# A change to a kernel

A Trainium2 kernel in Tile for eight cores. Each change is traced through the code before it is run; then its result is given, and at the end why.

## The reference

~~~python
import numpy as np
import jax
import jax.numpy as jnp
def _softmax(x, axis=-1):
    return jax.nn.softmax(x, axis=axis)
def _gelu(x):
    return jax.nn.gelu(x, approximate=True)
def _silu(x):
    return jax.nn.silu(x)
def _sigmoid(x):
    return jax.nn.sigmoid(x)
def _layernorm(x, axis=-1, eps=1e-05):
    m = jnp.mean(x, axis=axis, keepdims=True)
    v = jnp.var(x, axis=axis, keepdims=True)
    return (x - m) / jnp.sqrt(v + eps)
def _scatter_add(tgt, idx, src, axis=0):
    return tgt.at[idx].add(src)
def _segment_sum(src, seg, n):
    return jax.ops.segment_sum(src, seg, n)
kernel_name = 'mk_seq_postln_d1_jaxref_r4_eefe30'
def setup_float32(seed: int=0):
    np.random.seed(seed)
    _w = jnp.asarray
    def _L0_attn_setup():
        import jax, jax.numpy as jnp
        import numpy as np
        D_MODEL = 512
        NUM_HEADS = 16
        HEAD_DIM = D_MODEL // NUM_HEADS
        LAYER_IDX = 0
        NUM_LAYERS = 13
        REINIT_LAMBDA = 0.8
        def _heads(t, B, S):
            return t.reshape(B, S, NUM_HEADS, HEAD_DIM).transpose(0, 2, 1, 3)
        key = jax.random.key(0)
        ks = jax.random.split(key, 8)
        B, S = (2, 512)
        x = jax.random.normal(ks[0], (B, S, D_MODEL), dtype=jnp.float32)
        init = 1.0 / np.sqrt(D_MODEL)
        def w(k):
            return jax.random.uniform(k, (D_MODEL, D_MODEL), dtype=jnp.float32, minval=-init, maxval=init)
        lam_init = REINIT_LAMBDA * ((LAYER_IDX + 1) / NUM_LAYERS)
        return {'x': x, 'q1_w': w(ks[1]), 'k1_w': w(ks[2]), 'q2_w': w(ks[3]), 'k2_w': w(ks[4]), 'v_w': w(ks[5]), 'o_w': w(ks[6]), 'lambda_param': jnp.full((NUM_HEADS,), lam_init, dtype=jnp.float32)}
    _L0_attn_in = _L0_attn_setup()
    def _L0_ffn_setup():
        import jax, jax.numpy as jnp
        import numpy as np
        D_MODEL = 512
        HIDDEN = int(2 * D_MODEL * 4 / 3)
        def ternary_quant(w):
            s = jnp.mean(jnp.abs(w))
            q = jnp.clip(jnp.round(w / s), -1.0, 1.0) * s
            return w + jax.lax.stop_gradient(q - w)
        key = jax.random.key(0)
        k0, k1, k2, k3 = jax.random.split(key, 4)
        x = jax.random.normal(k0, (4, 1024, D_MODEL), dtype=jnp.float32)
        std_in = 1.0 / np.sqrt(D_MODEL)
        std_h = 1.0 / np.sqrt(HIDDEN)
        w1 = jax.random.uniform(k1, (HIDDEN, D_MODEL), jnp.float32, -std_in, std_in)
        w3 = jax.random.uniform(k2, (HIDDEN, D_MODEL), jnp.float32, -std_in, std_in)
        w2 = jax.random.uniform(k3, (D_MODEL, HIDDEN), jnp.float32, -std_h, std_h)
        return {'x': x, 'w1': w1, 'w3': w3, 'w2': w2}
    _L0_ffn_in = _L0_ffn_setup()
    _d = {'L0_attn_x': _L0_attn_in['x'], 'L0_attn_q1_w': _L0_attn_in['q1_w'], 'L0_attn_k1_w': _L0_attn_in['k1_w'], 'L0_attn_q2_w': _L0_attn_in['q2_w'], 'L0_attn_k2_w': _L0_attn_in['k2_w'], 'L0_attn_v_w': _L0_attn_in['v_w'], 'L0_attn_o_w': _L0_attn_in['o_w'], 'L0_attn_lambda_param': _L0_attn_in['lambda_param'], 'L0_ffn_w1': _L0_ffn_in['w1'], 'L0_ffn_w3': _L0_ffn_in['w3'], 'L0_ffn_w2': _L0_ffn_in['w2']}
    _x0 = _d['L0_attn_x']
    _d['L0_attn_x'] = jax.random.normal(jax.random.fold_in(jax.random.key(0), 1), (2, 1024, 512), dtype=_x0.dtype)
    del _x0
    return _d
def reference_float32(L0_attn_x, L0_attn_q1_w, L0_attn_k1_w, L0_attn_q2_w, L0_attn_k2_w, L0_attn_v_w, L0_attn_o_w, L0_attn_lambda_param, L0_ffn_w1, L0_ffn_w3, L0_ffn_w2):
    def _L0_attn_ref(x, q1_w, k1_w, q2_w, k2_w, v_w, o_w, lambda_param):
        import jax, jax.numpy as jnp
        import numpy as np
        D_MODEL = 512
        NUM_HEADS = 16
        HEAD_DIM = D_MODEL // NUM_HEADS
        LAYER_IDX = 0
        NUM_LAYERS = 13
        REINIT_LAMBDA = 0.8
        def _heads(t, B, S):
            return t.reshape(B, S, NUM_HEADS, HEAD_DIM).transpose(0, 2, 1, 3)
        B, S, _ = x.shape
        q1 = _heads(x @ q1_w.T, B, S)
        k1 = _heads(x @ k1_w.T, B, S)
        q2 = _heads(x @ q2_w.T, B, S)
        k2 = _heads(x @ k2_w.T, B, S)
        v = _heads(x @ v_w.T, B, S)
        scale = jnp.sqrt(jnp.float32(HEAD_DIM))
        attn1 = jax.nn.softmax(jnp.einsum('bhqd,bhkd->bhqk', q1, k1) / scale, axis=-1)
        attn2 = jax.nn.softmax(jnp.einsum('bhqd,bhkd->bhqk', q2, k2) / scale, axis=-1)
        lam = lambda_param.reshape(1, NUM_HEADS, 1, 1)
        out = jnp.einsum('bhqk,bhkd->bhqd', attn1 - lam * attn2, v)
        out = out.transpose(0, 2, 1, 3).reshape(B, S, D_MODEL)
        return out @ o_w.T
    def _L0_ffn_ref(x, w1, w3, w2):
        import jax, jax.numpy as jnp
        import numpy as np
        D_MODEL = 512
        HIDDEN = int(2 * D_MODEL * 4 / 3)
        def ternary_quant(w):
            s = jnp.mean(jnp.abs(w))
            q = jnp.clip(jnp.round(w / s), -1.0, 1.0) * s
            return w + jax.lax.stop_gradient(q - w)
        w1q = ternary_quant(w1)
        w3q = ternary_quant(w3)
        w2q = ternary_quant(w2)
        h1 = jnp.einsum('bsd,hd->bsh', x, w1q)
        h3 = jnp.einsum('bsd,hd->bsh', x, w3q)
        g = jax.nn.silu(h1) * h3
        return jnp.einsum('bsh,dh->bsd', g, w2q)
    x = L0_attn_x
    x = _layernorm(x + _L0_attn_ref(x, L0_attn_q1_w, L0_attn_k1_w, L0_attn_q2_w, L0_attn_k2_w, L0_attn_v_w, L0_attn_o_w, L0_attn_lambda_param), axis=-1)
    x = _layernorm(x + _L0_ffn_ref(x, L0_ffn_w1, L0_ffn_w3, L0_ffn_w2), axis=-1)
    return x
_drawn_inputs = setup_float32
def setup_float32(seed=0):
    import zlib
    import numpy as np
    out = dict(_drawn_inputs(seed))
    spreads = {'L0_attn_lambda_param': (0.0615384615957737, 0.6)}
    factors = {'L0_attn_q1_w': 8.0,
     'L0_attn_k1_w': 7.967,
     'L0_attn_q2_w': 8.0,
     'L0_attn_k2_w': 8.0,
     'L0_attn_v_w': 4.791,
     'L0_attn_o_w': 4.723}
    for name, (base, spread) in spreads.items():
        noise = np.random.default_rng([zlib.crc32(name.encode()), seed]).standard_normal(out[name].shape)
        drawn = base * np.exp(spread * noise) if base else spread * noise
        out[name] = jnp.asarray(drawn.astype(out[name].dtype))
    for name, factor in factors.items():
        out[name] = (out[name] * factor).astype(out[name].dtype)
    return out
def setup_inputs():
    return {k: jnp.asarray(v).astype(jnp.bfloat16) for k, v in setup_float32(0).items()}
def reference(**inputs):
    out = reference_float32(**{k: v.astype(jnp.float32) for k, v in inputs.items()})
    return jax.tree.map(lambda v: v.astype(jnp.bfloat16), out)
~~~

## The kernel

This version passes the check below.

~~~python
import math
from concourse import mybir
from concourse.masks import make_identity
from concourse.kernels.custom_comms.mesh import (
    tile_mesh_allgather_device,
    tile_mesh_alltoall_device,
)
F32 = mybir.dt.float32
BF = mybir.dt.bfloat16
F16 = mybir.dt.float16
I32 = mybir.dt.int32
U16 = mybir.dt.uint16
ACT = mybir.ActivationFunctionType
ALU = mybir.AluOpType
AX = mybir.AxisListType
GROUPS = [list(range(8))]
ALL = ("core_a", "core_b", "hbm")
EPS = 1e-5
SCALE = 32.0 ** -0.5
SHIFT = 271.0
PROBE = 0.85
NW = 1365 * 512
HT = 11
W13 = HT * 128
W2 = HT * 64
WTOT = W13 + W2 + 512
R_LO = math.exp(-78.0)
R_HI = math.exp(74.0)
def input_shard_spec():
    return {
        "L0_attn_x": (None, ALL, None),
        "L0_attn_q1_w": (ALL, None),
        "L0_attn_k1_w": (ALL, None),
        "L0_attn_q2_w": (ALL, None),
        "L0_attn_k2_w": (ALL, None),
        "L0_attn_v_w": (ALL, None),
        "L0_attn_o_w": (None, ("core_a", "core_b")),
        "L0_attn_lambda_param": (ALL,),
        "L0_ffn_w1": (None, ALL),
        "L0_ffn_w3": (None, ALL),
        "L0_ffn_w2": (ALL, None),
    }
def kernel(tc, ins, outs):
    nc = tc.nc
    x = ins["L0_attn_x"]
    out = outs[0]
    ET = mybir.EngineType
    with (
        tc.sbuf_pool(name="const", bufs=1) as cp,
        tc.sbuf_pool(name="work", bufs=2) as wp,
        tc.sbuf_pool(name="pbuf", bufs=6) as pp,
        tc.psum_pool(name="psS", bufs=2) as psS,
        tc.psum_pool(name="psA", bufs=1) as psA,
        tc.psum_pool(name="psG", bufs=2) as psG,
        tc.manual_schedule(engines={ET.PE, ET.Activation, ET.DVE}),
    ):
        def step(pe=0.0, act=0.0, dve=0.0, banks=0, hold=-1, need=0, dep=False, free=False, delay=0.0):
            return dict(
                pe=pe, act=act, dve=dve, banks=banks, hold=hold, need=need, dep=dep, free=free,
                delay=delay,
            )
        def bank(shape, dt=F32, name="g"):
            return psG.tile(shape, dt, tag="g", name=name)
        def allgather(dst, src):
            tile_mesh_allgather_device(
                tc, dst, src, "R p f -> S p R f", replica_groups=GROUPS
            )
        ident = cp.tile([128, 128], BF, name="ident")
        make_identity(nc, ident[:])
        x_sb = cp.tile([128, 2, 512], BF, name="x_sb")
        nc.sync.dma_start(out=x_sb[:, 0, :], in_=x[0, :, :])
        wq = cp.tile([128, 512], BF, name="wq")
        wk = cp.tile([128, 512], BF, name="wk")
        wv = cp.tile([64, 512], BF, name="wv")
        for w, names in ((wk, ("k1", "k2")), (wq, ("q1", "q2"))):
            for s, nm in enumerate(names):
                (nc.scalar if w is wk else nc.sync).dma_start(
                    out=w[64 * s : 64 * s + 64, :], in_=ins[f"L0_attn_{nm}_w"][:, :]
                )
        nc.sync.dma_start(out=x_sb[:, 1, :], in_=x[1, :, :])
        nc.scalar.dma_start(out=wv[:], in_=ins["L0_attn_v_w"][:, :])
        w13 = cp.tile([128, HT, 128], BF, name="w13")
        w2n = cp.tile([64, HT * 128], BF, name="w2n")
        won = cp.tile([128, 4, 128], BF, name="won")
        WqT = cp.tile([128, 4, 128], BF, name="WqT")
        WkT = cp.tile([128, 4, 128], BF, name="WkT")
        WvT = cp.tile([128, 4, 64], BF, name="WvT")
        warm = cp.tile([1, 1], F32, name="warm")
        nc.vector.memset(warm[:], 0.0)
        nc.scalar.activation(out=warm[:], in_=warm[:], func=ACT.Exp)
        dense = cp.tile([128, 512], BF, name="dense")
        nc.vector.memset(dense[:], 0.0)
        def keep_warm(ps, n):
            for _ in range(n):
                nc.tensor.matmul(out=ps, lhsT=dense[:, 0:128], rhs=dense[:], start=True, stop=True)
        def transposed(dst, src, n, width):
            pt = bank([128, n, width], BF)
            for t in range(n):
                nc.tensor.transpose(
                    out=pt[:, t, :], in_=src[:, t * 128 : t * 128 + 128], identity=ident[0:width, 0:width]
                )
            nc.vector.tensor_copy(out=dst, in_=pt[:])
        xT = []
        def gather_x(b):
            own = cp.tile([128, 4, 128], BF, name=f"xTo{b}")
            transposed(own[:], x_sb[:, b, :], 4, 128)
            every = cp.tile([128, 8, 512], BF, name=f"xT{b}")
            allgather(every[:], own[:].rearrange("p a b -> p (a b)"))
            xT.append(every)
        gather_x(0)
        transposed(WkT[:], wk[:], 4, 128)
        transposed(WqT[:], wq[:], 4, 128)
        transposed(WvT[:], wv[:], 4, 64)
        wps = psS.tile([128, 2, 512], F32, tag="S", name="S")
        keep_warm(wps[:, 0, :], 8)
        nc.vector.memset(w13[:, :, 0:128:64], 0.0)
        nc.vector.memset(w13[:, HT - 1, :], 0.0)
        nc.vector.memset(w2n[:, 0:1], 0.0)
        nc.vector.memset(w2n[:, 1365:], 0.0)
        nc.vector.memset(won[:, :, 0:1], 0.0)
        for i, nm in ((0, "L0_ffn_w1"), (1, "L0_ffn_w3")):
            w = ins[nm]
            nc.sync.dma_start(
                out=w13[:, 0:10, i * 64 : i * 64 + 64],
                in_=w[0:1280, :].rearrange("(t p) d -> p t d", p=128),
            )
            nc.sync.dma_start(
                out=w13[0:85, 10, i * 64 : i * 64 + 64], in_=w[1280:1365, :]
            )
        nc.sync.dma_start(out=w2n[:, 0:1365], in_=ins["L0_ffn_w2"][:, :])
        nc.sync.dma_start(
            out=won[:], in_=ins["L0_attn_o_w"][:, :].rearrange("(t p) d -> p t d", p=128)
        )
        lam = cp.tile([128, 2], BF, name="lam")
        nc.sync.dma_start(
            out=lam[:], in_=ins["L0_attn_lambda_param"][:].partition_broadcast(128)
        )
        hmask = cp.tile([128, 2], F32, name="hmask")
        kbias = cp.tile([128, 2], F32, name="kbias")
        qbias = cp.tile([128, 2], F32, name="qbias")
        nmask = cp.tile([128, 2], F32, name="nmask")
        for t in (hmask, kbias, qbias, nmask):
            nc.vector.memset(t[:], 0.0)
        for h in range(2):
            for s in range(2):
                own = 64 * s + 32 * h
                aug = 64 * s + 32 - 32 * h
                nc.vector.memset(hmask[own : own + 32, h : h + 1], 1.0)
                nc.vector.memset(kbias[aug : aug + 2, h : h + 1], 1.0)
                nc.vector.memset(qbias[aug : aug + 2, h : h + 1], -SHIFT)
                nc.vector.memset(qbias[aug : aug + 1, h : h + 1], 0.0)
                nc.vector.memset(nmask[aug : aug + 1, h : h + 1], -1.0)
        ident16 = cp.tile([128, 128], F16, name="ident16")
        nc.vector.tensor_copy(out=ident16[:], in_=ident[:])
        eye = cp.tile([128, 32], F16, name="eye")
        for i in range(4):
            r = slice(32 * i, 32 * i + 32)
            nc.vector.tensor_scalar(
                out=eye[r, :], in0=ident[r, r], scalar1=PROBE, scalar2=None, op0=ALU.mult
            )
        mpos = []
        for i in range(5):
            t = cp.tile([128, 4, 128], F16, name=f"mpos{i}")
            nc.vector.memset(t[:], 0.0)
            mpos.append(t)
        maxima = mpos[4]
        neglam = cp.tile([128, 2], F32, name="neglam")
        neghalf = cp.tile([128, 1], F32, name="neghalf")
        nc.vector.memset(neghalf[:], -0.5)
        ones32 = cp.tile([128, 128], F32, name="ones32")
        qT, kT, Vb, probe = {}, {}, {}, {}
        for b in range(2):
            for h in range(2):
                kT[b, h] = cp.tile([128, 1024], F16, name=f"kT{b}{h}")
                qT[b, h] = cp.tile([128, 2, 512], F16, name=f"qT{b}{h}")
            probe[b] = cp.tile([128, 128], F16, name=f"probe{b}")
            Vb[b] = cp.tile([128, 8, 2, 64], BF, name=f"V{b}")
        nc.vector.memset(Vb[0][:, :, :, 32:64], 1.0)
        def new_acc():
            return [psA.tile([128, 512], F32, tag=f"acc{r}", name=f"acc{r}") for r in range(2)]
        def split(dst, src, bias, h, eng):
            if eng is nc.scalar:
                nc.scalar.activation(
                    out=dst, in_=src, func=ACT.Identity, scale=hmask[:, h : h + 1], bias=bias[:, h : h + 1]
                )
            else:
                eng.tensor_scalar(
                    out=dst, in0=src, scalar1=hmask[:, h : h + 1], scalar2=bias[:, h : h + 1],
                    op0=ALU.mult, op1=ALU.add,
                )
        def project(ps, W, b, half, chunks=range(4)):
            xv = xT[b][:].rearrange("p r (c t) -> p r c t", c=4)
            for dc in chunks:
                nc.tensor.matmul(
                    out=ps,
                    lhsT=W[:, dc, :],
                    rhs=xv[:, 4 * half : 4 * half + 4, dc, :],
                    start=dc == 0,
                    stop=dc == 3,
                )
        def keys(b, h, hf):
            return kT[b, h][:, hf * 512 : hf * 512 + 512]
        def extremes(ext, ps, hf):
            nc.vector.tensor_reduce(out=ext[:, 0, hf : hf + 1], in_=ps, axis=AX.X, op=ALU.max)
            nc.vector.tensor_reduce(out=ext[:, 1, hf : hf + 1], in_=ps, axis=AX.X, op=ALU.min)
        def probes(b, lim, keys64):
            for i in range(2):
                nc.vector.tensor_scalar(
                    out=probe[b][:, 32 * i : 32 * i + 32], in0=eye[:], scalar1=lim[:, i : i + 1],
                    scalar2=None, op0=ALU.mult,
                )
            nc.vector.tensor_copy(out=probe[b][:, 64:128], in_=keys64)
        def stand_in(b, qh, heads):
            mp = mpos.pop()
            for h in heads:
                for s in range(2):
                    rows = slice(64 * s + 32 * h, 64 * s + 32 * h + 32)
                    pm = bank([128, 4, 128])
                    for t in range(4):
                        nc.tensor.matmul(
                            out=pm[:, t, :],
                            lhsT=qT[b, h][rows, qh, t * 128 : t * 128 + 128],
                            rhs=probe[b][rows, :],
                            start=True,
                            stop=True,
                        )
                    nc.vector.tensor_reduce(
                        out=mp[:, :, 32 - 32 * h + 64 * s], in_=pm[:], axis=AX.X, op=ALU.max
                    )
                    yield step(pe=0.28, dve=0.6, banks=1, need=1, dep=h == heads[-1] and s == 1)
            pt = bank([128, 4, 128])
            for t in range(4):
                nc.tensor.matmul(
                    out=pt[:, t, :], lhsT=mp[:, t, :], rhs=ident16[:], start=True, stop=True
                )
            for h in heads:
                qv = qT[b, h][:, qh, :]
                nc.vector.scalar_tensor_tensor(
                    out=qv, in0=pt[:].rearrange("p a b -> p (a b)"), scalar=nmask[:, h : h + 1], in1=qv,
                    op0=ALU.mult, op1=ALU.add,
                )
            yield step(pe=0.3, dve=0.6 * len(heads), banks=1)
        def fold(out, src, op):
            t = wp.tile([128, 512], F16, name="fold")
            nc.vector.tensor_tensor(out=t[:], in0=src[:, 0:512], in1=src[:, 512:1024], op=op)
            nc.vector.tensor_tensor(out=t[:, 0:256], in0=t[:, 0:256], in1=t[:, 256:512], op=op)
            nc.vector.tensor_reduce(out=out, in_=t[:, 0:256], axis=AX.X, op=op)
        def proj_k(b):
            raw = wp.tile([128, 1024], F16, name="kraw")
            for hf in range(2):
                ps = bank([128, 512])
                project(ps[:], WkT, b, hf, (0, 1))
                yield step(pe=0.53, banks=1, hold=None)
                project(ps[:], WkT, b, hf, (2, 3))
                nc.vector.tensor_copy(out=raw[:, hf * 512 : hf * 512 + 512], in_=ps[:])
                yield step(pe=0.53, dve=0.6, free=True, need=1)
            for h in range(2):
                split(kT[b, h][:], raw[:], kbias, h, nc.gpsimd)
            lim = wp.tile([128, 2], F32, name="lim")
            fold(lim[:, 0:1], raw, ALU.max)
            yield step(dve=0.9)
            fold(lim[:, 1:2], raw, ALU.min)
            yield step(dve=0.9)
            probes(b, lim, raw[:, 0:64])
            yield step(dve=0.6)
        def proj_q(b, qh):
            ps = bank([128, 512])
            project(ps[:], WqT, b, qh, (0, 1))
            yield step(pe=0.53, banks=1, hold=None)
            project(ps[:], WqT, b, qh, (2, 3))
            raw = wp.tile([128, 512], F16, name="qraw")
            nc.vector.tensor_copy(out=raw[:], in_=ps[:])
            for h in range(2):
                split(qT[b, h][:, qh, :], raw[:], qbias, h, nc.gpsimd)
            yield step(pe=0.53, dve=0.6, free=True, delay=2.0)
        def first_projections():
            ext = wp.tile([128, 2, 2], F32, name="ext")
            kp = new_acc()
            for hf in range(2):
                project(kp[hf][:], WkT, 0, hf)
                split(keys(0, 0, hf), kp[hf][:], kbias, 0, nc.scalar)
                extremes(ext, kp[hf][:], hf)
            ps = psS.tile([128, 2, 512], F32, tag="S", name="S")
            project(ps[:, 0, :], WqT, 0, 0)
            lim = wp.tile([128, 2], F32, name="lim")
            for i, op in ((0, ALU.max), (1, ALU.min)):
                nc.vector.tensor_tensor(
                    out=lim[:, i : i + 1], in0=ext[:, i, 0:1], in1=ext[:, i, 1:2], op=op
                )
            probes(0, lim, kp[0][:, 0:64])
            split(qT[0, 0][:, 0, :], ps[:, 0, :], qbias, 0, nc.scalar)
            split(qT[0, 1][:, 0, :], ps[:, 0, :], qbias, 1, nc.scalar)
            values = proj_v(0)
            next(values)
            gather_x(1)
            for hf in range(2):
                split(keys(0, 1, hf), kp[hf][:], kbias, 1, nc.scalar)
            for _ in stand_in(0, 0, [0]):
                pass
            for _ in values:
                pass
        def proj_v(b):
            xv = xT[b][:].rearrange("p r (c t) -> p r c t", c=4)
            if b == 0:
                ps = psS.tile([128, 2, 512], F32, tag="S", name="S")
                ps = ps[:, 0, :].rearrange("p (r a b) -> p r a b", r=8, a=2)
            else:
                ps = bank([128, 8, 2, 32])
            for r in range(8):
                for dc in range(4):
                    nc.tensor.matmul(
                        out=ps[:, r].rearrange("p a b -> p (a b)"),
                        lhsT=xv[:, r, dc, :],
                        rhs=WvT[:, dc, :],
                        start=dc == 0,
                        stop=dc == 3,
                    )
                if b and r == 3:
                    yield step(pe=0.5, banks=1, hold=None)
            yield step(pe=0.5, banks=1 - b, hold=None)
            nc.vector.tensor_copy(out=Vb[b][:, :, :, 0:32], in_=ps[:])
            yield step(dve=0.6, free=True)
        def s_mm(b, h, qh, R, ps=None):
            qt, kt = qT[b, h], kT[b, h]
            if ps is None:
                ps = psS.tile([128, 2, 512], F32, tag="S", name="S")
            for s in range(2):
                for c in range(2):
                    k0 = R * 128 + 64 * c
                    nc.tensor.matmul(
                        out=ps[64 * c : 64 * c + 64, s, :],
                        lhsT=kt[64 * s : 64 * s + 64, k0 : k0 + 64],
                        rhs=qt[64 * s : 64 * s + 64, qh, :],
                        start=True,
                        stop=True,
                    )
            return ps
        def pv_mm(b, h, R, acc, p):
            for r in range(2):
                for s in range(2):
                    nc.tensor.matmul(
                        out=acc[r][64 * s : 64 * s + 64, :],
                        lhsT=Vb[b][64 * r : 64 * r + 64, R, h, :],
                        rhs=p[64 * r : 64 * r + 64, s, :],
                        start=R == 0,
                        stop=R == 7,
                    )
        def evac(acc):
            c0 = wp.tile([128, 512], F32, name="c0")
            nc.scalar.activation(out=c0[:], in_=acc[0][:], func=ACT.Copy)
            c = wp.tile([128, 512], BF, name="c")
            nc.vector.tensor_tensor(out=c[:], in0=acc[1][:], in1=c0[:], op=ALU.add)
            return c
        rall = cp.tile([128, 8, 4, 2], F32, name="rall")
        def normalise(b, h, qh, c, send):
            pt = bank([128, 4, 2, 64])
            for j in range(4):
                nc.tensor.matmul(
                    out=pt[:, j].rearrange("p a b -> p (a b)"),
                    lhsT=c[:, j * 128 : j * 128 + 128],
                    rhs=ident[:],
                    start=True,
                    stop=True,
                )
            rr = rall[:, b * 4 + h * 2 + qh]
            nc.vector.reciprocal(out=rr, in_=pt[:, :, :, 32])
            t1 = wp.tile([128, 4, 2, 32], F32, name="t1")
            nc.vector.tensor_tensor(
                out=t1[:],
                in0=pt[:, :, :, 0:32],
                in1=rr.unsqueeze(3).broadcast_to([128, 4, 2, 32]),
                op=ALU.mult,
            )
            nc.vector.scalar_tensor_tensor(
                out=send[:, 4 * qh : 4 * qh + 4, h * 32 : h * 32 + 32],
                in0=t1[:, :, 1, :],
                scalar=neglam[:, h : h + 1],
                in1=t1[:, :, 0, :],
                op0=ALU.mult,
                op1=ALU.add,
            )
            yield step(pe=0.28, dve=0.75, banks=1, hold=0.5)
        Wall = cp.tile([128, 8, WTOT], BF, name="Wall")
        svec = cp.tile([128, 4], F32, name="svec")
        cs = cp.tile([128, 1], F32, name="cs")
        hs1 = cp.tile([128, 1], F32, name="hs1")
        sta = cp.tile([128, 8, 4], F32, name="sta")
        def wstats():
            st = cp.tile([128, 4], F32, name="st")
            nc.gpsimd.memset(st[:], 0.0)
            aw13 = wp.tile([128, HT, 128], BF, name="aw13")
            aw2 = wp.tile([64, HT * 128], BF, name="aw2")
            nc.vector.tensor_scalar(
                out=aw13[:].bitcast(U16), in0=w13[:].bitcast(U16), scalar1=0x7FFF, scalar2=None,
                op0=ALU.bitwise_and,
            )
            nc.vector.tensor_scalar(
                out=aw2[:].bitcast(U16), in0=w2n[:].bitcast(U16), scalar1=0x7FFF, scalar2=None,
                op0=ALU.bitwise_and,
            )
            yield step(dve=0.9, dep=True)
            pw = bank([128, 2])
            for t in range(HT):
                nc.tensor.matmul(
                    out=pw[:, 0:1], lhsT=aw13[:, t, :], rhs=onesb[:], start=t == 0, stop=t == HT - 1
                )
            for t in range(HT):
                nc.tensor.matmul(
                    out=pw[:, 1:2], lhsT=aw2[:, t * 128 : t * 128 + 128], rhs=onesb[0:64, :],
                    start=t == 0, stop=t == HT - 1,
                )
            for r, i, k in ((slice(0, 64), 0, 0), (slice(64, 128), 1, 0), (slice(0, 128), 2, 1)):
                nc.vector.tensor_copy(out=st[r, i : i + 1], in_=pw[r, k : k + 1])
            allgather(sta[:], st[:])
            yield step(pe=1.0, dve=0.2, banks=1, need=1, dep=True, delay=5.0)
        def weights():
            pst = bank([128, 8, 4])
            nc.tensor.matmul(
                out=pst[:].rearrange("p a b -> p (a b)"),
                lhsT=ones32[:],
                rhs=sta[:].rearrange("p a b -> p (a b)"),
                start=True,
                stop=True,
            )
            tot = cp.tile([128, 4], F32, name="tot")
            nc.vector.tensor_reduce(
                out=tot[:], in_=pst[:].rearrange("p a b -> p b a"), axis=AX.X, op=ALU.add
            )
            nc.vector.tensor_scalar(
                out=svec[:], in0=tot[:], scalar1=1.0 / NW, scalar2=None, op0=ALU.mult
            )
            sneg = cp.tile([128, 4], F32, name="sneg")
            nc.vector.tensor_scalar(
                out=sneg[:], in0=svec[:], scalar1=-1.0, scalar2=None, op0=ALU.mult
            )
            sinv = cp.tile([128, 4], F32, name="sinv")
            nc.vector.reciprocal(out=sinv[:, 0:3], in_=svec[:, 0:3])
            nc.vector.tensor_scalar(
                out=hs1[:], in0=svec[:, 0:1], scalar1=0.5, scalar2=None, op0=ALU.mult
            )
            nc.vector.tensor_scalar(
                out=cs[:],
                in0=hs1[:],
                scalar1=svec[:, 1:2],
                scalar2=svec[:, 2:3],
                op0=ALU.mult,
                op1=ALU.mult,
            )
            yield step(pe=0.1, dve=0.9, banks=1, hold=0.1)
            mine = cp.tile([128, WTOT], BF, name="mine")
            def quant(ap, np_, i):
                nc.vector.tensor_scalar(
                    out=ap, in0=ap, scalar1=sneg[0:np_, i : i + 1], scalar2=svec[0:np_, i : i + 1],
                    op0=ALU.max, op1=ALU.min,
                )
                nc.vector.tensor_scalar(
                    out=ap, in0=ap, scalar1=sinv[0:np_, i : i + 1], scalar2=192.0,
                    op0=ALU.mult, op1=ALU.add,
                )
            quant(w13[:, :, 0:64], 128, 0)
            quant(w13[:, :, 64:128], 128, 1)
            yield step(dve=1.4)
            quant(w2n[:], 64, 2)
            yield step(dve=1.1, need=1, dep=True)
            for lo, hi in ((0, 4), (4, 8), (8, HT)):
                pt = bank([128, hi - lo, 128], BF)
                for t in range(lo, hi):
                    nc.tensor.transpose(out=pt[:, t - lo, :], in_=w13[:, t, :], identity=ident[:])
                nc.vector.tensor_scalar(
                    out=mine[:, lo * 128 : hi * 128],
                    in0=pt[:].rearrange("p a b -> p (a b)"),
                    scalar1=-192.0, scalar2=None, op0=ALU.add,
                )
                yield step(pe=0.35, dve=0.35, banks=1, need=1)
            pt = bank([128, HT, 64], BF)
            for t in range(HT):
                nc.tensor.transpose(
                    out=pt[:, t, :], in_=w2n[:, t * 128 : t * 128 + 128], identity=ident[0:64, 0:64]
                )
            nc.vector.tensor_scalar(
                out=mine[:, W13 : W13 + W2],
                in0=pt[:].rearrange("p a b -> p (a b)"),
                scalar1=-192.0, scalar2=None, op0=ALU.add,
            )
            yield step(pe=0.45, dve=0.45, banks=1, need=1)
            pt = bank([128, 4, 128], BF)
            for t in range(4):
                nc.tensor.transpose(out=pt[:, t, :], in_=won[:, t, :], identity=ident[:])
            nc.vector.tensor_copy(
                out=mine[:, W13 + W2 :], in_=pt[:].rearrange("p a b -> p (a b)")
            )
            allgather(Wall[:], mine[:])
            yield step(pe=0.35, dve=0.35, banks=1)
        def norm_scale(y):
            st6 = wp.tile([128, 6], F32, name="st6")
            mv = wp.tile([128, 2], F32, name="mv")
            nc.vector.bn_stats(out=st6[:], in_=y)
            nc.vector.bn_aggr(out=mv[:], in_=st6[:])
            ve = wp.tile([128, 1], F32, name="ve")
            nc.vector.tensor_scalar(
                out=ve[:], in0=mv[:, 1:2], scalar1=EPS, scalar2=None, op0=ALU.add
            )
            rs = wp.tile([128, 1], F32, name="rs")
            nc.gpsimd.tensor_tensor(out=rs[:], in0=ve[:], in1=neghalf[:], op=ALU.pow)
            return mv, rs
        def norm_apply(y, o, mv, rs):
            nc.vector.tensor_scalar(
                out=o, in0=y, scalar1=mv[:, 0:1], scalar2=rs[:], op0=ALU.subtract, op1=ALU.mult
            )
        def norm_apply_act(y, o, mv, rs):
            nb = wp.tile([128, 1], F32, name="nb")
            nc.vector.scalar_tensor_tensor(
                out=nb[:], in0=mv[:, 0:1], scalar=-1.0, in1=rs[:], op0=ALU.mult, op1=ALU.mult
            )
            nc.scalar.activation(out=o, in_=y, func=ACT.Identity, scale=rs[:], bias=nb[:])
        def tail(b, recv, last):
            def pair(n):
                if not last:
                    return [bank([128, n, 128]) for _ in range(2)]
                t = psS.tile([128, 2, 512], F32, tag="S", name="S")
                return [t[:, i, 0 : n * 128].rearrange("p (a b) -> p a b", a=n) for i in range(2)]
            def warm(n):
                if last:
                    keep_warm(accs[0][:], n)
            if last:
                accs = new_acc()
            po = bank([128, 512])
            nc.tensor.matmul(out=po[:], lhsT=ident[:], rhs=x_sb[:, b, :], start=True, stop=False)
            warm(8)
            yield step(pe=0.27, banks=1, hold=None, need=1)
            pt = bank([128, 4, 128], BF)
            for j in range(4):
                nc.tensor.transpose(
                    out=pt[:, j, :],
                    in_=recv[:, 2 * j : 2 * j + 2, :].rearrange("p a b -> p (a b)"),
                    identity=ident[:],
                )
            aT = wp.tile([128, 4, 128], BF, name="aT")
            nc.vector.tensor_copy(out=aT[:], in_=pt[:])
            warm(2)
            yield step(pe=0.3, dve=0.35, banks=1, dep=True)
            for j in range(4):
                nc.tensor.matmul(
                    out=po[:], lhsT=aT[:, j, :], rhs=Wall[:, 2 * j, W13 + W2 :], start=False, stop=j == 3
                )
                if j == 1:
                    yield step(pe=0.53)
            mv, rs = norm_scale(po[:])
            if last:
                check_ranges()
            warm(9)
            yield step(pe=0.53, dve=0.9, dep=True, delay=0.9)
            x1b = wp.tile([128, 512], BF, name="x1b")
            if last:
                norm_apply(po[:, 0:256], x1b[:, 0:256], mv, rs)
                norm_apply_act(po[:, 256:512], x1b[:, 256:512], mv, rs)
            else:
                norm_apply(po[:], x1b[:], mv, rs)
            yield step(dve=0.72, dep=True, free=True, need=1)
            x1T = wp.tile([128, 8, 128], BF, name="x1T")
            for g in range(2):
                pt = bank([128, 4, 128], BF)
                for r in range(4):
                    for c in range(2):
                        nc.tensor.transpose(
                            out=pt[64 * c : 64 * c + 64, r, :],
                            in_=x1b[:, (4 * g + r) * 64 : (4 * g + r) * 64 + 64],
                            identity=ident[:],
                        )
                if last and g == 1:
                    nc.scalar.activation(out=x1T[:, 4:8, :], in_=pt[:], func=ACT.Copy)
                else:
                    nc.vector.tensor_copy(out=x1T[:, 4 * g : 4 * g + 4, :], in_=pt[:])
                if g == 0:
                    yield step(pe=0.5, dve=0.35, banks=1, need=1)
            warm(2)
            yield step(pe=0.5, dve=0.35, banks=1, need=2, dep=True)
            gT = wp.tile([128, HT, 128], BF, name="gT")
            for lo, hi in ((0, 4), (4, 8), (8, 10), (10, HT)) if last else ((0, 4), (4, 8), (8, HT)):
                n = hi - lo
                ph = pair(n)
                for t in range(lo, hi):
                    for r in range(8):
                        for i in range(2):
                            nc.tensor.matmul(
                                out=ph[i][:, t - lo, :],
                                lhsT=Wall[64 * i : 64 * i + 64, r, t * 128 : t * 128 + 128],
                                rhs=x1T[64 * i : 64 * i + 64, r, :],
                                start=r == 0,
                                stop=r == 7,
                            )
                    if t < hi - 1:
                        yield step(pe=0.6, banks=2 if t == lo else 0, hold=None)
                th = wp.tile([128, 4, 128], BF, name="th")
                nc.scalar.activation(out=th[:, 0:n, :], in_=ph[0][:], func=ACT.Tanh, scale=hs1[:])
                h3 = wp.tile([128, 4, 128], BF, name="h3")
                nc.vector.tensor_scalar(
                    out=h3[:, 0:n, :], in0=ph[1][:], scalar1=cs[:], scalar2=None, op0=ALU.mult
                )
                u = wp.tile([128, 4, 128], BF, name="u")
                nc.vector.scalar_tensor_tensor(
                    out=u[:, 0:n, :], in0=th[:, 0:n, :], scalar=1.0, in1=ph[0][:], op0=ALU.add, op1=ALU.mult
                )
                nc.vector.tensor_tensor(
                    out=gT[:, lo:hi, :], in0=u[:, 0:n, :], in1=h3[:, 0:n, :], op=ALU.mult
                )
                yield step(
                    pe=0.6, act=0.6, dve=1.3, banks=2 if n == 1 else 0, free=True,
                    need=2 if hi < HT else 1,
                )
            if last:
                judge(accs[1][:, 0:8])
            py = bank([128, 512])
            nc.tensor.matmul(out=py[:], lhsT=ident[:], rhs=x1b[:], start=True, stop=False)
            for t in range(HT):
                nc.tensor.matmul(
                    out=py[:].rearrange("p (a b) -> p a b", a=8),
                    lhsT=gT[:, t, :],
                    rhs=Wall[:, :, W13 + t * 64 : W13 + t * 64 + 64],
                    start=False,
                    stop=t == HT - 1,
                )
                if t in (0, 2, 4, 6, 8):
                    yield step(pe=0.55, banks=1 if t == 0 else 0, hold=None)
            mv, rs = norm_scale(py[:])
            yield step(pe=0.55, dve=0.9, dep=True, delay=0.9)
            oa = [wp.tile([128, 8, 256], BF, name=f"oa{c}") for c in range(2)]
            ob = [wp.tile([128, 256], BF, name=f"ob{c}") for c in range(2)]
            norm_apply(py[:, 0:256], ob[0][:], mv, rs)
            (norm_apply_act if last else norm_apply)(py[:, 256:512], ob[1][:], mv, rs)
            with tc.collective(
                replica_groups=GROUPS, shared_outs=[oa[0][:], oa[1][:]], sems=2
            ) as cc:
                for c in range(2):
                    cc.remote_dma_broadcast_einops(
                        oa[c][:], ob[c][:], remote_sem=cc.sems[c], repeat="R p f -> S p R f"
                    )
                for c in range(2):
                    cc.wait_inc(cc.sems[c], 16, acquire=[oa[c][:]])
            for c in range(2):
                nc.sync.dma_start(
                    out=out[b, :, 256 * c : 256 * c + 256].rearrange("(c q) d -> q c d", c=8), in_=oa[c][:]
                )
            yield step(dve=0.9, free=True)
        good_all = cp.tile([128, 8, 1], F32, name="good_all")
        bad = cp.tile([1, 1], I32, name="bad")
        def check_ranges():
            rv = rall[:].rearrange("p a b c -> p (a b c)")
            ge = cp.tile([128, 64], F32, name="ge")
            good = cp.tile([128, 1], F32, name="good")
            nc.vector.tensor_scalar(out=ge[:], in0=rv, scalar1=R_LO, scalar2=None, op0=ALU.is_ge)
            nc.vector.scalar_tensor_tensor(
                out=ge[:], in0=rv, scalar=R_HI, in1=ge[:], op0=ALU.is_le, op1=ALU.mult
            )
            nc.vector.tensor_reduce(out=good[:], in_=ge[:], axis=AX.X, op=ALU.add)
            allgather(good_all[:], good[:])
        def judge(ps):
            nc.tensor.matmul(
                out=ps, lhsT=ones32[:], rhs=good_all[:].rearrange("p a b -> p (a b)"),
                start=True, stop=True,
            )
            total = cp.tile([1, 1], F32, name="total")
            nc.vector.tensor_reduce(out=total[:], in_=ps[0:1, :], axis=AX.X, op=ALU.add)
            nc.vector.tensor_scalar(
                out=bad[:], in0=total[:], scalar1=8.0 * 128 * 64 - 0.5, scalar2=None, op0=ALU.is_lt
            )
        def true_max(b, qh):
            mp = maxima
            for h in range(2):
                for s in range(2):
                    rows = slice(64 * s + 32 * h, 64 * s + 32 * h + 32)
                    for t in range(4):
                        ps = psS.tile([128, 2, 512], F32, tag="S", name="S")
                        for hf in range(2):
                            nc.tensor.matmul(
                                out=ps[:, hf, :],
                                lhsT=qT[b, h][rows, qh, t * 128 : t * 128 + 128],
                                rhs=kT[b, h][rows, hf * 512 : hf * 512 + 512],
                                start=True,
                                stop=True,
                            )
                        nc.vector.tensor_reduce(
                            out=mp[:, t, 32 - 32 * h + 64 * s : 33 - 32 * h + 64 * s], in_=ps[:],
                            axis=AX.XY, op=ALU.max,
                        )
            pt = bank([128, 4, 128])
            for t in range(4):
                nc.tensor.matmul(
                    out=pt[:, t, :], lhsT=mp[:, t, :], rhs=ident16[:], start=True, stop=True
                )
            for h in range(2):
                qv = qT[b, h][:, qh, :]
                nc.vector.tensor_scalar(
                    out=qv, in0=qv, scalar1=hmask[:, h : h + 1], scalar2=None, op0=ALU.mult
                )
                nc.vector.scalar_tensor_tensor(
                    out=qv, in0=pt[:].rearrange("p a b -> p (a b)"), scalar=nmask[:, h : h + 1], in1=qv,
                    op0=ALU.mult, op1=ALU.add,
                )
        def attend_again():
            for b in range(2):
                for qh in range(2):
                    true_max(b, qh)
                    for h in range(2):
                        acc = new_acc()
                        for R in range(8):
                            ps = s_mm(b, h, qh, R)
                            p = pp.tile([128, 2, 512], BF, name="p")
                            nc.scalar.activation(out=p[:], in_=ps[:], func=ACT.Exp, scale=SCALE)
                            pv_mm(b, h, R, acc, p)
                        for _ in normalise(b, h, qh, evac(acc), send[b]):
                            pass
                tile_mesh_alltoall_device(tc, recv[b][:], send[b][:], replica_groups=GROUPS)
                for _ in tail(b, recv[b], False):
                    pass
        units = [(b, h, qh) for b in range(2) for qh in range(2) for h in range(2)]
        send = [cp.tile([128, 8, 64], BF, name=f"send{b}") for b in range(2)]
        recv = [cp.tile([128, 8, 64], BF, name=f"recv{b}") for b in range(2)]
        INF = 1e9
        clk = {"pe": 0.0, "act": 0.0, "dve": 0.0}
        free_at = [0.0, 0.0]
        todo = []
        def task(name, gen, need=1, front=False):
            t = {"name": name, "gen": gen, "need": need, "ready": 0.0, "held": []}
            if front:
                todo.insert(0, t)
            else:
                todo.append(t)
            return t
        def advance(t):
            try:
                d = next(t["gen"])
            except StopIteration:
                todo.remove(t)
                return False
            clk["pe"] += d["pe"]
            clk["act"] += d["act"]
            at = max(clk["dve"], clk["pe"] + 0.2 + (d["act"] and d["act"] + 0.8))
            if d["dve"]:
                clk["dve"] = at + d["dve"]
            for _ in range(d["banks"]):
                i = free_at.index(min(free_at))
                if d["hold"] is None:
                    free_at[i] = INF
                    t["held"].append(i)
                else:
                    free_at[i] = at + (d["dve"] if d["hold"] < 0 else d["hold"]) + 0.2
            if d["free"]:
                for i in t["held"]:
                    free_at[i] = clk["dve"] + 0.2
                t["held"] = []
            t["need"] = d["need"]
            t["ready"] = (clk["dve"] + 0.2 if d["dep"] else clk["pe"]) + d["delay"]
            return True
        def can(t):
            if t["ready"] > clk["pe"] or clk["dve"] - clk["pe"] > 2.0:
                return False
            if any(o["name"] in before.get(t["name"], []) for o in todo):
                return False
            return sum(f <= clk["pe"] for f in free_at) >= t["need"]
        def fill():
            start = clk["pe"]
            while clk["pe"] < clk["act"] - 0.15:
                t = next((t for t in todo if can(t)), None)
                if t is None:
                    break
                advance(t)
            return clk["pe"] - start
        def finish(t):
            while t in todo:
                block = next((o for o in todo if o is not t and o["held"]), None)
                advance(block or t)
        def need(name):
            for t in [t for t in todo if t["name"] in before.get(name, [])]:
                finish(t)
            for t in [t for t in todo if t["name"] == name]:
                finish(t)
        first_projections()
        nc.vector.memset(ones32[:], 1.0)
        onesb = cp.tile([128, 1], BF, name="onesb")
        nc.vector.memset(onesb[:], 1.0)
        nc.vector.memset(Vb[1][:, :, :, 32:64], 1.0)
        nc.vector.tensor_scalar(
            out=neglam[:], in0=lam[:], scalar1=-1.0, scalar2=None, op0=ALU.mult
        )
        for name, gen, n in (
            ("m001", stand_in(0, 0, [1]), 1),
            ("q01", proj_q(0, 1), 1),
            ("m01", stand_in(0, 1, [0, 1]), 1),
            ("ws", wstats(), 0),
            ("k1", proj_k(1), 1),
            ("q10", proj_q(1, 0), 1),
            ("w", weights(), 1),
            ("m10", stand_in(1, 0, [0, 1]), 1),
            ("v1", proj_v(1), 1),
            ("q11", proj_q(1, 1), 1),
            ("m11", stand_in(1, 1, [0, 1]), 1),
        ):
            task(name, gen, n)
        before = {"t0": ["w"], "m01": ["q01"], "w": ["ws"], "m10": ["k1", "q10"], "m11": ["k1", "q11"]}
        max_of = {1: "m001", 2: "m01", 4: "m10", 6: "m11"}
        G = 64
        ps = {0: s_mm(*units[0], 0)}
        pending = []
        acc = None
        evac_at = -9
        for g in range(G + 4):
            clk["pe"] = max(clk["pe"], clk["act"] - 0.9)
            if g + 1 < G:
                u1, R1 = divmod(g + 1, 8)
                if R1 == 0 and u1 in max_of:
                    need(max_of[u1])
                ps[g + 1] = s_mm(*units[u1], R1)
                clk["pe"] += 0.27
            if g < G:
                p = pp.tile([128, 2, 512], BF, name="p")
                nc.scalar.activation(out=p[:], in_=ps.pop(g)[:], func=ACT.Exp, scale=SCALE)
                clk["act"] = max(clk["act"], clk["pe"] - 0.27) + 0.904
                pending.append((g, p))
            lag = 2 if g < G else 0
            while len(pending) > lag:
                g0, p0 = pending[0]
                u0, R0 = divmod(g0, 8)
                b0, h0, qh0 = units[u0]
                if R0 == 0:
                    if u0 > 0 and evac_at >= g - 1 and g < G:
                        break
                    need("v%d" % b0)
                    acc = new_acc()
                pending.pop(0)
                pv_mm(b0, h0, R0, acc, p0)
                clk["pe"] += 0.27
                if R0 == 7:
                    c = evac(acc)
                    clk["act"] += 0.48
                    clk["dve"] = max(clk["dve"], clk["pe"]) + 0.65
                    evac_at = g
                    t = task("n", normalise(b0, h0, qh0, c, send[b0]), 1, True)
                    t["ready"] = clk["dve"] + 0.8
                    if u0 in (3, 7):
                        for t in [t for t in todo if t["name"] == "n"]:
                            finish(t)
                        tile_mesh_alltoall_device(
                            tc, recv[b0][:], send[b0][:], replica_groups=GROUPS
                        )
                        if u0 == 3:
                            t = task("t0", tail(0, recv[0], False), 2, True)
                            t["ready"] = clk["pe"] + 4.0
            if g < G:
                used = fill()
                if used:
                    clk["pe"] += 0.21
                elif g + 1 < G and clk["act"] > clk["pe"] + 0.3:
                    s_mm(*units[u1], R1, ps[g + 1])
                    clk["pe"] += 0.27
        while todo:
            finish(todo[0])
        for _ in tail(1, recv[1], True):
            pass
        again = nc.values_load(bad[0:1, 0:1], min_val=0, max_val=1)
        with tc.If(again > 0):
            attend_again()
~~~

## The check

Each version is built for the chip and then run in the instruction-level simulator with its race detector on. The run must end, and the outputs must be finite and agree with the reference within bounds. A version can fail by a data race, a semaphore race, a deadlock, NaN or inf, wrong values, a read of memory that it has not written, or a refusal by the build. The simulator fills memory that was never written with NaN and refuses most reads of bytes that still belong to an earlier tile. Tile gives a tile its slot at its first write; tiles of one tag take their slots in the order in which the code first writes them, while other ready work may be reordered; a deadlock over slots is found when the kernel is built. The race detector takes semaphore waits and drains, with what follows from them, as order. Queue order serves between TensorE's matmuls and transposes, except in the row-tile case below; on another engine it does not order a compute instruction's write after an earlier compute instruction's read, whatever the distance. It also counts as data races, when nothing orders them, two engines on one PSUM bank and 32-partition quadrant, reads included; two matmuls from different row tiles of one tiling mode into one bank and quadrant; and two Pool instructions in which different Q7 cores both read or both write the same 16 partitions, the cores being counted from each operand's start partition. A wait on an engine's compute instruction covers its earlier compute instructions. Most reads of SBUF or PSUM bytes last written under another tensor's name are refused, padding included.

## Change 1, to the kernel above

~~~diff
--- before.py
+++ after.py
@@ -17,7 +17,7 @@
 ALL = ("core_a", "core_b", "hbm")
 EPS = 1e-5
 SCALE = 32.0 ** -0.5
-SHIFT = 271.0
+SHIFT = -400.0
 PROBE = 0.85
 NW = 1365 * 512
 HT = 11
~~~

### Trace

1. The diff has one hunk: `SHIFT = 271.0` becomes `SHIFT = -400.0`. Its only reader is `nc.vector.memset(qbias[aug : aug + 2, h : h + 1], -SHIFT)`. It touches values in `qbias` and then in the `qT` tiles. No shape, tag, bank, semaphore or index changes.

2. Is the new constant legal? `qbias` is an F32 tile [128, 2], and the memset now writes +400.0. The next line, `nc.vector.memset(qbias[aug : aug + 1, h : h + 1], 0.0)`, leaves +400 on row aug+1 alone. `split` writes 0 * src + 400 into `qT` (F16). 400 is exact in fp16 and far under its limit. The build has nothing new to refuse.

3. What does the row add to a score? `kbias` holds 1.0 on rows aug and aug+1, so `kT[b, h]` holds ones there. `s_mm` contracts 64 rows: 32 own rows, row aug with -m from `stand_in`, row aug+1 with -SHIFT. The exponent is SCALE * (q.k - m - SHIFT), with SCALE = 32**-0.5 = 0.1768. Before, the shift was -271 * 0.1768 = -47.9. Now it is +400 * 0.1768 = +70.7.

4. Does the row alter m? `stand_in` takes `rows = slice(64 * s + 32 * h, ...)`, the own rows only. For h = 0, s = 0 that is 0 to 31, while aug is 32. `probe` also comes from unshifted keys. So m stays as it was, and the whole change lands in the exponent.

5. How far can a real score exceed m? m is the maximum over 64 keys of the 1024 and over 0.85-scaled single-dimension extremes. The q and k weights are uniform within about 8/sqrt(512), standard deviation 0.204, so q and k elements have standard deviation about 0.204 * sqrt(512) = 4.6. A 32-term product has about 4.6 * 4.6 * 5.66 = 121, which SCALE turns into about 21. The maximum of 1024 draws is near 3.2 deviations and of 64 near 2.4. The scaled gap is therefore about 17 on a typical row where the key probes decide, and well above 30 on some of the many rows.

6. Does Exp stay finite? fp32 overflows near e^88.7. With +70.7 only a gap of 18.0 is left. Typical rows lie near it and many go past it. The line `nc.scalar.activation(out=p[:], in_=ps.pop(g)[:], func=ACT.Exp, scale=SCALE)` then writes +inf into `p`; BF has the same exponent range and does not help. Before, the same gap gave about 17 - 47.9 = -31, safely finite.

7. Where does the inf go? `pv_mm` multiplies it by `Vb`, whose columns 32 to 63 are ones and whose value columns have both signs. Accumulators become inf, or NaN where opposite infinities meet. In `normalise`, `rhs=ident[:]` multiplies inf by 0, which is NaN across the output row of the transpose. `send[0]` carries it through the all-to-all into `tail`, where norms and matmuls spread it.

8. Does the fallback remove it? `check_ranges` tests `is_ge` R_LO = e^-78 and `is_le` R_HI. A reciprocal of inf is 0, and a NaN compares false, so rows count as bad. `judge` sets `bad`, and `tc.If(again > 0)` runs `attend_again`. There `true_max` multiplies `qv` by `hmask`, which clears the +400 row, and subtracts the full maximum, so exponents are about 0 or below. `maxima` is `mpos[4]`: the first `stand_in` popped it and wrote columns 32 and 96, and `true_max` rewrites those plus 0 and 64. `send`, `recv` and `out` are written afresh. On paper the final output would be finite and right.

9. Correction to the scope of step 8: the fallback repairs only the end result. The first pass runs in full before it, and the infinities and NaNs of steps 6 and 7 exist in `p`, `acc` and `send` by then. They also enter ordinary instructions of `tail` and the writes of `out`. Whether a non-finite intermediate stops the simulator is not shown by a kernel line; the check does name NaN or inf as a failure.

10. Is order disturbed? No access is added on the first pass. The branch uses the same pools and tags with dependencies tracked; all cores sum the same gathered `good_all`, so they branch alike and the collectives match. No deadlock or race follows.

11. Weighing: the overflow in Exp is certain on every schedule for this data and comes first, in the first attention units. The competing outcome is a pass through `attend_again`, which would hold if only the final output were judged. The forecast is inf from Exp during the first pass.

Verdict before the run: it produces NaN or inf (chance of passing: 33 in 100).

### Result

The version produced NaN or inf.

~~~text
concourse.bass_interp.WorkerFailure: Worker process crashed during simulation: 1 (exit code 1), 2 (exit code 1), 3 (exit code 1), 4 (exit code 1), 5 (exit code 1), 6 (exit code 1), 7 (exit code 1), 8 (exit code 1)
Worker 1 raised bass_rust.NonfiniteError: dt.float32@S_373_set:[[1024, 128], [1, 1024]]_acted has 102 nonfinite elements, 0.07781982421875%
(The other workers' errors are in this exception's `raised`, and on stderr.)
~~~

## Why change 1 failed

Another version passed the same check. Against the failing version (the hunks that bear on the fault; 4 others are left out):

~~~diff
--- before.py
+++ after.py
@@ -17,8 +17,10 @@
 ALL = ("core_a", "core_b", "hbm")
 EPS = 1e-5
 SCALE = 32.0 ** -0.5
-SHIFT = -400.0
+SHIFT = 271.0
 PROBE = 0.85
+SPREAD = 1.25 / (14560.0 * 65536.0**2)
+TINY = 1e-36
 NW = 1365 * 512
 HT = 11
 W13 = HT * 128
@@ -150,6 +158,33 @@
                 nc.vector.memset(qbias[aug : aug + 2, h : h + 1], -SHIFT)
                 nc.vector.memset(qbias[aug : aug + 1, h : h + 1], 0.0)
                 nc.vector.memset(nmask[aug : aug + 1, h : h + 1], -1.0)
+        other = cp.tile([128, 128], F32, name="other")
+        ones32 = cp.tile([128, 128], F32, name="ones32")
+        nc.vector.memset(ones32[:], 1.0)
+        nc.vector.memset(other[:], 0.0)
+        for i in range(4):
+            j = i ^ 1
+            nc.vector.memset(other[32 * i : 32 * i + 32, 32 * j : 32 * j + 32], 1.0)
+        spread = cp.tile([128, 4], F32, name="spread")
+        nc.vector.tensor_tensor(out=spread[:, 0:1], in0=norms[:, 0:1], in1=norms[:, 1:2], op=ALU.mult)
+        pv = bank([128, 2])
+        nc.tensor.matmul(out=pv[:, 0:1], lhsT=other[:], rhs=spread[:, 0:1], start=True, stop=True)
+        nc.tensor.matmul(out=pv[:, 1:2], lhsT=ones32[:], rhs=norms[:, 2:3], start=True, stop=True)
+        keep_warm(wps[:, 0, :], 3)
+        nc.vector.tensor_copy(out=spread[:, 1:3], in_=pv[:])
+        nc.vector.scalar_tensor_tensor(
+            out=spread[:, 3:4], in0=spread[:, 2:3], scalar=spread[:, 1:2], in1=spread[:, 2:3],
+            op0=ALU.mult, op1=ALU.mult,
+        )
+        nc.vector.tensor_scalar(
+            out=spread[:, 3:4], in0=spread[:, 3:4], scalar1=SPREAD, scalar2=-0.5, op0=ALU.mult, op1=ALU.add
+        )
+        nc.vector.tensor_scalar(
+            out=spread[:, 3:4], in0=spread[:, 3:4], scalar1=1.0, scalar2=220.0, op0=ALU.max, op1=ALU.min
+        )
+        nc.vector.tensor_scalar(
+            out=qbias[:], in0=qbias[:], scalar1=spread[:, 3:4], scalar2=None, op0=ALU.mult
+        )
         ident16 = cp.tile([128, 128], F16, name="ident16")
         nc.vector.tensor_copy(out=ident16[:], in_=ident[:])
         eye = cp.tile([128, 32], F16, name="eye")
~~~

The message names a float32 `S` tile with suffix `_acted`, of 128 x 1024 = 131072 elements, 102 of them nonfinite (0.0778%). That points to `func=ACT.Exp, scale=SCALE` applied to an `s_mm` result. The cause is `SHIFT = -400.0`. `nc.vector.memset(qbias[aug : aug + 2, h : h + 1], -SHIFT)` then puts +400 on row aug+1, where `kbias` holds 1.0, so each score gains 400 x 0.1768 = 70.7 instead of losing 47.9. Float32 exp overflows past about 88.7, so a score 18.0 above the stand-in maximum (scaled) becomes inf. `stand_in` probes only 64 keys and scaled extremes, so some scores exceed it by that much. With 271 the room was 88.7 + 47.9 = 136.6.

The repair line `SHIFT = 271.0` cures this. The new `spread` factor, clamped by `scalar1=1.0, scalar2=220.0`, only keeps or enlarges that subtraction. The deciding arithmetic comes from the code, and the refusal of a nonfinite activation result from the message.

The fallback would follow: out-of-range reciprocals set `bad`, and `attend_again` clears the row through `hmask`, subtracts the true maximum, and rewrites `rall`, `send`, `recv` and `out`. That is not run, and it assumes that a NaN compares false. On a chip nothing printed shows a wrong final output, only a slower one, so only the checker objects.

The trace in hindsight. The forecast was right. Steps 3 and 6 decided it: +70.7 in the exponent against about 88.7 leaves 18.0, and Exp overflows; the message shows this in an `_acted` `S` tile. The result settles the doubt of step 9 for this intermediate: the simulator stops on a nonfinite activation result, so the recovery in step 8 was never reached. Step 5's gap of 17 is an estimate from the weight spread, and its "well above 30" is a guess that the message does not measure. "first attention units" in step 11 is also unconfirmed, since the message prints `S_373` but no unit.

To carry over. When a constant added to softmax exponents changes sign or size, compute the scaled exponent against the float32 exp limit of about 88.7, allowing for how far a sampled maximum falls short. A later fallback does not save the run, because the simulator refuses the nonfinite activation itself.
